# A change to a kernel

A Trainium2 kernel in raw Bass for eight cores. Each change is traced through the code before it is run; then its result is given, and at the end why.

## The inputs

From the reference program:

~~~python
kernel_name = 'mk_decoder_preln_d2_seqx_r4_fc1d6d'
~~~

The reference program's inputs, by name, type and shape, before any split over the cores:

~~~text
x: float32 [4, 512, 512]
ctx_1024: float32 [4, 512, 256]
L0_attn_weight_qkv: float32 [768, 512]
L0_attn_weight_proj: float32 [512, 512]
L0_xattn_Wq: float32 [128, 256]
L0_xattn_bq: float32 [128]
L0_xattn_Wk: float32 [128, 256]
L0_xattn_bk: float32 [128]
L0_ffn_w_gate: float32 [512, 2048]
L0_ffn_w_up: float32 [512, 2048]
L0_ffn_w_down: float32 [2048, 512]
L1_attn_Wq_down: float32 [384, 512]
L1_attn_q_ln_g: float32 [384]
L1_attn_q_ln_b: float32 [384]
L1_attn_Wq_up: float32 [3072, 384]
L1_attn_bq_up: float32 [3072]
L1_attn_Wkv_down: float32 [192, 512]
L1_attn_kv_ln_g: float32 [128]
L1_attn_kv_ln_b: float32 [128]
L1_attn_Wkv_up: float32 [4096, 128]
L1_attn_bkv_up: float32 [4096]
L1_attn_Wo: float32 [512, 2048]
L1_xattn_in_proj_w: float32 [512, 256]
L1_xattn_conv_w: float32 [512, 1, 4]
L1_xattn_conv_b: float32 [512]
L1_xattn_x_proj_w: float32 [48, 512]
L1_xattn_dt_proj_w: float32 [512, 16]
L1_xattn_dt_proj_b: float32 [512]
L1_xattn_A_log: float32 [512, 16]
L1_xattn_D: float32 [512]
L1_ffn_w1: float32 [1408, 512]
L1_ffn_w2: float32 [1408, 512]
L1_ffn_w3: float32 [512, 1408]
~~~

## The kernel

This version passes the check below. Parts that the changes do not touch are left out, as marked.

~~~python
from contextlib import ExitStack
import concourse.bass as bass
from concourse import mybir
F32 = mybir.dt.float32
F32R = mybir.dt.float32r
BF16 = mybir.dt.bfloat16
ALU = mybir.AluOpType
ACT = mybir.ActivationFunctionType
AX_X = mybir.AxisListType.X
NCORES = 8
P = 128
NB = 4
NT = 512
NP = NT // P
# ... lines 15 to 98 left out
def stage_early(nc, g):
    with ExitStack() as ctx:
# ... lines 101 to 104 left out
        s = dict(f.s, **sems("att0", "ident_load small_load x_load0 x_load1 x_load2 load0 load1 aw_load0 aw_load1 aw_load2 wo_load aw_hi aw_lo_a aw_lo_b power norm "
                             "xt_ps hi lo q_ps q_in kv_ps kv_in prod dot mx sub ex sm rc probs pv sum1 att "
                             "at_ps at_in o_ps x_add t_load0 t_load1 t_load2 t_load3 t_sum"))
        cs = sems("cross", "stats var eps rstd nmr norm xt_ps in o_ps x_add")
# ... lines 109 to 121 left out
        at = sb("att0_at", [P, KD, P])
# ... lines 123 to 175 left out
        with nc.Block() as block:
# ... lines 177 to 410 left out
            def _(dve):
# ... lines 412 to 505 left out
                for p in range(NP + 3):
                    queries, end, second, mlp = parts(p)
                    more = p + 1 < NP
                    if second:
                        stats1_of(0, p - 2, s["x_add"])
                    if mlp:
                        stats1_of(1, p - 3, cs["x_add"])
# ... lines 513 to 551 left out
                    if second:
                        dve.wait_ge(cs["o_ps"], p - 1)
                        dve.tensor_tensor(g.X[:, p - 2], g.X[:, p - 2], op[:], ALU.add).then_inc(cs["x_add"], 1)
# ... lines 555 to 567 left out
                    if end:
                        dve.wait_ge(s["o_ps"], p)
                        dve.tensor_tensor(g.X[:, p - 1], g.X[:, p - 1], op[:], ALU.add).then_inc(s["x_add"], 1)
# ... lines 571 to 573 left out
            def _(pe):
# ... lines 575 to 652 left out
                for p in range(NP + 3):
# ... lines 654 to 681 left out
                    if second:
                        pe.wait_ge(cs["in"], p - 1)
                        pe.wait_ge(s["x_add"], p - 1)
# ... lines 685 to 702 left out
                    if end:
                        pe.wait_ge(s["at_in"], p)
                        if second:
                            pe.wait_ge(cs["x_add"], p - 1)
# ... lines 707 to 719 left out
def stage_ffn0(nc, g):
    with ExitStack() as ctx:
        sb, ps, sems = tensors(nc, ctx)
        s = sems("ffn0", "wg_hi wg_lo wd_load0 wd_load1 wd_hi wd_lo gu_ps sg h a cm t1 t2 hs h_hi h_lo down o_ps x_add exp ln soft sum dt du input "
# ... lines 724 to 755 left out
        with nc.Block() as block:
# ... lines 757 to 870 left out
            def _(dve):
# ... lines 872 to 965 left out
                for t in range(NP):
                    dve.wait_ge(s["o_ps"], t + 1)
                    dve.tensor_tensor(g.X[:, t], g.X[:, t], op[t][:], ALU.add).then_inc(s["x_add"], 1)
                    d = g.down
                    dve.wait_ge(s["x_add"], t + 1)
# ... lines 971 to 1179 left out
                    pe.wait_ge(s["norm"], t + 1)
                    if t >= 2:
                        pe.wait_ge(s["lo"], t - 1)
                    for c in range(KD):
                        last = pe.transpose(tp[t % 2][:, c * P:(c + 1) * P], xn[:, t, c * P:(c + 1) * P], g.ident[:])
                    last.then_inc(s["xt"], 1)
                pe.wait_ge(s["w_lo_a"], KD // 2)
                pe.wait_ge(s["w_lo_b"], KD // 2)
                for t in range(NP):
                    pe.wait_ge(s["lo"], t + 1)
                    if t >= 2:
                        pe.wait_ge(s["d_in"], t - 1)
                    for bank, at, n in ((cp, 0, QL), (kp, QL, QK - QL)):
                        for k in range(KD):
                            last = mm3(pe, bank[t % 2][:, 0:n], [xt[:, h, k, cols(t)] for h in range(2)],
                                       [w[:, h, k * QK + at:k * QK + at + n] for h in range(2)], k == 0, k == KD - 1)
                    last.then_inc(s["d_ps"], 1)
                def turn_latents(half):
                    tiles = range(half * NOWN, (half + 1) * NOWN)
                    pe.wait_ge(s["norm2"], 2 * (tiles[-1] + 1))
                    for c in range(NCH):
                        if half:
                            pe.wait_ge(s["t_hi0"], c + 1)
                        for t in tiles:
                            last = pe.transpose(up[c][:, cols(t)], down[:, t, c * P:(c + 1) * P], g.ident[:])
                        last.then_inc(s["t_ps"], 1)
                turn_latents(0)
                pe.wait_ge(s["d_in"], NP - 1)
                for t in range(NP):
                    pe.wait_ge(s["kr"], 5 * t + 5)
                    last = pe.transpose(up[NCH][:, cols(t)], kr[:, t].rearrange("p a d -> p (a d)"), g.ident[:])
                last.then_inc(s["kr_ps"], 1)
                turn_latents(1)
def pair_load(sp, g, piece, r):
    at, size = W1_PIECES[piece]
    if r:
        sp.wait_ge(g.s[f"{piece}_lo"], W1_CHUNKS[piece] * r)
    sp.dma_start(g.raw[piece][:], g.dram["pair_w"][r, :, at:at + size]).then_inc(g.s[f"{piece}_load"], 16)
def pair_chunk(g, piece, r, h, k):
    at, size = W1_PIECES[piece]
    n = size // W1_CHUNKS[piece]
    return g.pair_w[:, r % 2, h, at + k * n:at + (k + 1) * n], g.raw[piece][:, k * n:(k + 1) * n]
def pair_hi(act, g, piece, r, k):
    out, raw = pair_chunk(g, piece, r, 0, k)
    act.wait_ge(g.s[f"{piece}_load"], 16 * (r + 1))
    act.copy(out, raw).then_inc(g.s[f"{piece}_hi"], 1)
def pair_lo(pool, g, piece, r, k):
    out, raw = pair_chunk(g, piece, r, 1, k)
    pool.wait_ge(g.s[f"{piece}_hi"], W1_CHUNKS[piece] * r + k + 1)
    lo_part(pool, out, raw, pair_chunk(g, piece, r, 0, k)[0]).then_inc(g.s[f"{piece}_lo"], 1)
def latent_heads(nc, g, s):
    with ExitStack() as ctx:
        def sb(name, shape, dt=F32):
            return ctx.enter_context(nc.sbuf_tensor(name, shape, dt))
        def ps(name, shape, dt=F32):
            return ctx.enter_context(nc.psum_tensor(name, shape, dt))
        U = 2
        rope, a_all = g.rope, g.a_all
        qn = sb("pair_qn", [P, 2, 2, NT], F32R)
        kn = sb("pair_kn", [P, 2, 2, NT], F32R)
        qr, swapped, rot = (sb(f"pair_{n}", [P, NT]) for n in ("qr", "qr_swapped", "rot"))
        qr_hi = sb("pair_qr_hi", [P, NT], F32R)
        qr1 = sb("pair_qr1", [P, 2, U, NT], F32R)
        qr2 = sb("pair_qr2", [P, 2, NT], F32R)
        v = sb("pair_v", [P, NP, 2 * DV])
        pr_ = sb("pair_probs", [P, NP, NT])
        pt = sb("pair_pt", [P, NP, NT])
        ot = sb("pair_ot", [P, 3, 2, NT], F32R)
        nmax, psum_, prec = (sb(f"pair_{n}", [P, NP]) for n in ("nmax", "psum", "prec"))
        loaded = sb("silu_loaded", [P, 1])
        AHEAD, NSTEP = CT, CT * NS
        NROW = 3
        rows_b, rows_c = sb("scan_rows_b", [P, NROW, NT]), sb("scan_rows_c", [P, NROW, HALF])
        da = sb("scan_da", [P, 2, NT])
        st = sb("scan_state", [P, 3, NT])
        sc = [ps(f"pair_s{k}", [P, NT]) for k in range(2)]
        tb = [ps(f"pair_t{k}", [P, NT]) for k in range(2)]
        gb = [ps(f"pair_g{k}", [P, NT]) for k in range(2)]
        ob = [ps(f"pair_o{k}", [P, NT]) for k in range(2)]
        KVO, OO = W1_PIECES["kv"][0], W1_PIECES["o"][0]
# ... lines 1260 to 1268 stand in the diff
            if at == 0:
                return [("v", 0, r), ("v", 1, r)]
# ... lines 1271 to 1277 stand in the diff
        FIRST = [("qr", 0, 0), ("kn", 0, 0), ("qn", 0, 0), ("kn", 1, 0), ("qn", 1, 0)]
        FILLS = FIRST + [f for r in range(PAIRS) for at in range(U * NP) for f in fills_of(r, at)]
        SPLIT = [f for f in FILLS if f[0] != "qr"]
        place = {f: n for n, f in enumerate(FILLS)}
        split_place = {f: n for n, f in enumerate(SPLIT)}
        low_place = {f: n for n, f in enumerate(f for f in SPLIT if f[0] != "v")}
        slot = lambda r, u: 2 if u else r % 2
        norm_sem = (s["norm_dve"], s["norm_act"])
        def target(kind, u):
            if kind == "v":
                return v[:, 2 * u:2 * u + 2, :]
            return (qn if kind == "qn" else kn)[:, u]
        def bank(f):
            b = gb[place[f] % 2]
            return b[:].rearrange("p (t d) -> p t d", t=2) if f[0] == "v" else b[:]
        def bias(r, c):
            return g.bias[:, r, c:c + 1]
        def bias_of(r, kind, u):
            return bias(r, {"qn": 0, "kn": 3}[kind] + u)
        def W(r, h, at, n):
            return g.pair_w[:, r % 2, h, at:at + n]
        with nc.Block() as block:
            @block.sync
            def _(sp):
                def load_rows(n):
                    if n >= NROW:
                        sp.wait_ge(s["dbu"], CT * (n - NROW + 1))
                        sp.wait_ge(s["z"], CT * (n - NROW + 1))
                    sp.dma_start(rows_b[:, n % NROW], g.bc_dram[n:n + 1].to_broadcast([P, NT])).then_inc(rows_load[n % NROW], 16)
                    sp.dma_start(rows_c[:, n % NROW], g.bc_dram[NS + n:NS + n + 1, HALF:].to_broadcast([P, HALF])).then_inc(rows_load[n % NROW], 16)
                def rotary(r):
                    half = DR // 2
                    sp.wait_ge(s["qr_in"], r + 1)
                    if r:
                        sp.wait_ge(s["rot"], r)
                    for k in range(2 * U):
                        sp.dma_start(swapped[k * half:(k + 1) * half], qr[(k ^ 1) * half:((k ^ 1) + 1) * half]).then_inc(s["qr_swap"], 16)
                    sp.wait_ge(s["qr_hi"], r + 1)
                    if r >= 2:
                        sp.wait_ge(s["s_ps"], U * NP * (r - 1))
                    for u in range(U):
                        for k in range(2):
                            sp.dma_start(qr1[k * DR:(k + 1) * DR, r % 2, u].bitcast(F32),
                                         qr_hi[u * DR:(u + 1) * DR].bitcast(F32)).then_inc(s["qr_dup"], 16)
                load_rows(0)
                load_rows(1)
                for piece in ("q", "kv"):
                    pair_load(sp, g, piece, 1)
                rotary(0)
                for piece in ("q", "kv"):
                    pair_load(sp, g, piece, 2)
                for r in range(PAIRS):
                    if r + 1 < PAIRS:
                        load_rows(2 * r + 2)
                        rotary(r + 1)
                        pair_load(sp, g, "o", r + 1)
                        load_rows(2 * r + 3)
                    if r + 3 < PAIRS:
                        for piece in ("kv", "q"):
                            pair_load(sp, g, piece, r + 3)
            @block.gpsimd
            def _(pool):
                def dbu(m):
                    n, ct = m // CT, m % CT
                    if ct == 0:
                        pool.wait_ge(rows_load[n % NROW], 32 * (n // NROW + 1))
                    if m >= 3:
                        pool.wait_ge(s["y"], m - 2)
                    pool.tensor_tensor(st[:, m % 3], g.u[:, ct], rows_b[:, n % NROW], ALU.mult).then_inc(s["dbu"], 1)
                def gate_rstd(tok):
                    rstd_of(pool, g, s, tok + 1, g.gate_mv[:, tok, 1:2], g.gate_rstd[:, tok:tok + 1])
                def step(m):
                    n, ct = m // CT, m % CT
                    if m + 1 < NSTEP:
                        dbu(m + 1)
                    own = st[:, m % 3, HALF:]
                    pool.wait_ge(s["scan"], m + 1)
                    pool.tensor_tensor(own, own, rows_c[:, n % NROW], ALU.mult).then_inc(s["z"], 1)
                    pool.wait_ge(s["z"], m + 1)
                    pool.tensor_tensor(g.y[:, ct], g.y[:, ct], own, ALU.add).then_inc(s["y"], 1)
# ... lines 1358 to 1375 left out
            def _(act):
# ... lines 1377 to 1382 left out
                def fill(f):
                    kind, u, r = f
                    act.wait_ge(s["f_ps"], place[f] + 1)
                    if kind == "qr":
# ... lines 1387 to 1391 left out
                    if kind == "v":
                        last = act.copy(target(kind, u), bank(f))
                    else:
                        last = act.activation(target(kind, u)[:, 0], bank(f), ACT.Identity, bias=bias_of(r, kind, u))
# ... lines 1396 to 1464 left out
            def _(dve):
# ... lines 1466 to 1482 left out
                def fill(f):
                    kind, u, r = f
                    if kind in ("qr", "v"):
                        return
                    dve.wait_ge(s["f_hi"], split_place[f] + 1)
                    out, hi = target(kind, u)[:, 1], target(kind, u)[:, 0]
                    dve.scalar_tensor_tensor(out=out, in0=bank(f), scalar=bias_of(r, kind, u), in1=hi.bitcast(F32),
                                             op0=ALU.add, op1=ALU.subtract).then_inc(s["f_lo"], 1)
# ... lines 1491 to 1503 left out
                def add(r, tok, out):
                    dve.wait_ge(s["w_ps"], NP * r + tok + 1)
                    if r:
                        dve.wait_ge(s["x_add"], NP * r)
                    dve.tensor_tensor(g.X[:, tok], g.X[:, tok], out[:], ALU.add).then_inc(s["x_add"], 1)
# ... lines 1509 to 1511 left out
                    dve.tensor_tensor_scan(st[:, n % 3], da[:, n % 2], st[:, n % 3], 0.0, ALU.mult, ALU.add).then_inc(s["scan"], 1)
                rotate_a(0)
                for n, f in enumerate(FIRST):
                    fill(f)
                    if n == 0:
                        scan(0)
                    if n == 3:
                        rotate_b(0)
                        scan(1)
                    if n == 4:
                        rotate_lo(0)
                        scan(2)
                for q in range(NP):
                    maximum(q, q)
                    if q:
                        normalise(q - 1, 0, q - 1)
                normalise(NP - 1, 0, NP - 1)
                scan(3)
                for r in range(PAIRS):
                    more_pairs = r + 1 < PAIRS
                    for u in range(U):
                        more = more_pairs or u < U - 1
                        for q in range(NP):
                            n = NP * (U * r + u) + q
                            at = NP * u + q
                            if r and at in add_at:
                                tok = add_at[at]
                                add(r - 1, tok, ob[out_bank[tok]])
                            if more:
                                maximum(n + NP, q)
                            if more:
                                scan(n + AHEAD)
                            if more and q:
                                normalise(n + NP - 1, (u + 1) % U, q - 1)
                            if q == 0 and r + u:
                                output(*divmod(U * r + u - 1, U))
                            if more_pairs:
                                if at == 1:
                                    rotate_a(r + 1)
                                    rotate_b(r + 1)
                                if at == 2:
                                    rotate_lo(r + 1)
                            for f in fills_of(r, at):
                                fill(f)
                        if more:
                            normalise(NP * (U * r + u + 2) - 1, (u + 1) % U, NP - 1)
                output(PAIRS - 1, U - 1)
                for tok in range(NP):
                    add(PAIRS - 1, tok, last_bank[tok])
                    dve.wait_ge(s["x_add"], NP * (PAIRS - 1) + tok + 1)
                    dve.bn_stats(g.gate_stats[:, tok, :], g.X[:, tok]).then_inc(s["stats"], 1)
                    dve.wait_ge(s["stats"], tok + 1)
                    dve.bn_aggr(g.gate_mv[:, tok, :], g.gate_stats[:, tok, :]).then_inc(s["var"], 1)
            @block.tensor
            def _(pe):
                def fill(f):
                    kind, u, r = f
                    if place[f] >= 2:
                        before = FILLS[place[f] - 2]
                        if before[0] == "qr":
                            pe.wait_ge(s["qr_in"], before[2] + 1)
                        elif before[0] == "v":
                            pe.wait_ge(s["f_hi"], split_place[before] + 1)
                        else:
                            pe.wait_ge(s["f_lo"], low_place[before] + 1)
                    piece = "q" if kind[0] == "q" else "kv"
                    pe.wait_ge(s[f"{piece}_lo"], W1_CHUNKS[piece] * (r + 1))
                    out = gb[place[f] % 2]
                    if kind == "v":
                        for half in range(2):
                            tok = (2 * u + half) * P
                            last = mm3(pe, out[:, half * 2 * DV:(half + 1) * 2 * DV], [g.ckv[:, h, tok:tok + P] for h in range(2)],
                                       [W(r, h, KVO + 2 * DN, 2 * DV) for h in range(2)])
                    elif kind == "kn":
                        last = mm3(pe, out[:], [W(r, h, KVO + u * DN, DN) for h in range(2)], [g.ckv[:, h] for h in range(2)])
                    else:
                        at = {"qn": u, "qr": 2}[kind] * P
                        for k in range(KQ):
                            last = mm3(pe, out[:], [W(r, h, k * 3 * P + at, P) for h in range(2)],
                                       [g.cq[:, h, k] for h in range(2)], k == 0, k == KQ - 1)
                    last.then_inc(s["f_ps"], 1)
                def scores(r, u, q):
                    if q == 0:
                        pe.wait_ge(s["f_lo"], low_place["qn", u, r] + 1)
                        pe.wait_ge(s["qr_dup"], DUP * (r + 1))
                        pe.wait_ge(s["qr_lo"], r + 1)
                    n = NP * (U * r + u) + q
                    if n >= 2:
                        pe.wait_ge(s["exp"], n - 1)
                    cols = slice(q * P, (q + 1) * P)
                    mm3(pe, sc[q % 2][:], [qn[:, u, h, cols] for h in range(2)], [kn[:, u, h] for h in range(2)], True, False)
                    pe.matmul(sc[q % 2][:], qr1[:, r % 2, u, cols], g.kr[:], start=False, stop=False)
                    pe.matmul(sc[q % 2][:], qr2[:, r % 2, cols], g.kr_of[u][:], start=False, stop=True).then_inc(s["s_ps"], 1)
                def project(r, tok, out, heads=range(U)):
                    if tok == 0:
                        pe.wait_ge(s["ot_lo"], U * r + heads[-1] + 1)
                        pe.wait_ge(s["o_lo"], W1_CHUNKS["o"] * (r + 1))
                    cols = slice(tok * P, (tok + 1) * P)
                    for u in heads:
                        last = mm3(pe, out[:], [ot[:, slot(r, u), h, cols] for h in range(2)],
                                   [W(r, h, OO + u * D, D) for h in range(2)], u == 0, u == U - 1)
                    if heads[-1] == U - 1:
                        last.then_inc(s["w_ps"], 1)
                def weighted(r, u, half):
                    h0 = U * r + u
                    pe.wait_ge(s["pt_in"], NP * h0 + 2 * half + 2)
                    if half == 0:
# ... lines 1619 to 1626 stand in the diff
                    if half:
                        done.then_inc(s["o_ps"], 1)
                for f in FIRST:
                    fill(f)
                for q in range(NP):
                    scores(0, 0, q)
                for r in range(PAIRS):
                    more_pairs = r + 1 < PAIRS
                    for u in range(U):
                        for q in range(NP):
                            n = NP * (U * r + u) + q
                            pe.wait_ge(norm_sem[u], NP * r + q + 1)
                            if n >= 2:
                                pe.wait_ge(s["pt_in"], n - 1)
                            for k in range(NP):
                                turned = pe.transpose(tb[q % 2][:, k * P:(k + 1) * P], pr_[:, q, k * P:(k + 1) * P], g.ident[:])
                            turned.then_inc(s["t_ps2"], 1)
                            if more_pairs or u < U - 1:
                                scores(r + (u + 1) // U, (u + 1) % U, q)
                            at = NP * u + q
                            if q == 0 and r + u:
                                weighted(*divmod(U * r + u - 1, U), 1)
                            for f in fills_of(r, at):
# ... lines 1650 to 1659 stand in the diff
                            if u and q and not more_pairs:
                                for tok in ((0,), (1, 2), (3,))[q - 1]:
                                    project(r, tok, last_bank[tok], [0])
                weighted(PAIRS - 1, U - 1, 1)
                for tok in range(NP):
                    project(PAIRS - 1, tok, last_bank[tok], [U - 1])
def stage_latent1(nc, g, down):
    with ExitStack() as ctx:
        sb, ps, sems = tensors(nc, ctx)
        s1 = sems("down", "load norm xt hi lo w_hi w_lo_a w_lo_b d_ps d_in stats var eps rstd norm2 t_ps t_mul0 t_mul1 t_hi0 t_hi1 kv_mul1 kv_hi1 t_lo gb kr kr_ps kr_hi kr_lo")
        g.s = sems("pair", "c_load a_exp consts q_load q_hi q_lo kv_load kv_hi kv_lo o_load o_hi o_lo rows0 rows1 rows2 dbu da scan z y f_ps f_hi f_lo "
                           "qr_in qr_swap rot1 rot2 rot qr_hi qr_lo qr_dup s_ps nmax exp prec norm_dve norm_act t_ps2 pt_in o_ps ot_hi ot_lo w_ps x_add stats var eps rstd")
        g.raw = {piece: sb(f"pair_raw_{piece}", [P, size]) for piece, (_, size) in W1_PIECES.items()}
        g.pair_w = sb("pair_w", [P, 2, 2, WPAIR], F32R)
        g.bias = sb("pair_bias", [P, PAIRS, 7])
        g.rope = sb("pair_rope", [P, 2, NT])
        g.a_all = sb("scan_a_all", [P, CT, NS])
        g.cq = sb("latent_cq", [P, 2, KQ, NT], F32R)
        g.ckv = sb("latent_ckv", [P, 2, NT], F32R)
        g.kr = sb("latent_kr", [P, NT], F32R)
        g.kr_of = [sb(f"latent_kr_of{u}", [P, NT], F32R) for u in range(2)]
        latent_down(nc, g, s1)
        down.close()
        latent_heads(nc, g, g.s)
def stage_last(nc, g):
    with ExitStack() as ctx:
        sb, ps, sems = tensors(nc, ctx)
        gs = sems("gate", "norm silu gated t_ps x_add")
        s = sems("ffn1", "stats var eps rstd idb a_step xq t_ps t_in g_ps u_ps sg h hmax b_step hq1 hq ht_ps ht_in o_ps x_out")
        NTILE = NOWN
        wq = sb("wq", [P, 3, KD * FF1], BF16)
        gate = sb("gate_xn", [P, NP, HALF])
        stats, mv = sb("ffn1_stats", [P, NTILE, 6]), sb("ffn1_mv", [P, NTILE, 2])
        rstd = sb("ffn1_rstd", [P, NTILE])
        idb = sb("ffn1_idb", [P, P], BF16)
        xn = sb("ffn1_xn", [P, D])
        xq = sb("ffn1_xq", [P, D], BF16)
        xt = sb("ffn1_xt", [P, KD, P], BF16)
        xm, xr, xs = (sb(f"ffn1_{n}", [P, NTILE]) for n in ("xm", "xr", "xs"))
        sizes = [(0, NT), (NT, NT), (2 * NT, FF1 - 2 * NT)]
        NBANK = len(sizes)
        hb, hm, hr, hs = sb("ffn1_hb", [P, NBANK]), *(sb(f"ffn1_{n}", [P, 1]) for n in ("hm", "hr", "hs"))
        dq = sb("ffn1_dq", [P, NTILE, 2])
        dq3 = sb("ffn1_dq3", [P, NTILE])
        sg = sb("ffn1_sg", [P, FF1])
        h = sb("ffn1_h", [P, FF1])
        hq = sb("ffn1_hq", [P, FF1], BF16)
        ht = sb("ffn1_ht", [P, KF1, P], BF16)
        gp, up = ([ps(f"ffn1_{n}{k}", [P, NT]) for k in range(NBANK)] for n in "gu")
        tp = ps("ffn1_t", [P, 2 * NT], BF16)
        op = ps("ffn1_o", [P, NT])
        turned_y = up[0:NOWN]
        mean, X = g.mean, g.X
        NA, NBS = 5, 4
        HA = 8
        HB = KF1 - HA
        with nc.Block() as block:
            @block.sync
            def _(sp):
                for n in range(3):
                    sp.dma_start(wq[:, n], g.wq_dram[n]).then_inc(g.wq_load[n], 16)
                for t in range(NTILE):
                    sp.wait_ge(s["x_out"], t + 1)
                    sp.dma_start(g.out[:, t, :], X[:, t, :]).then_inc(g.stored, 16)
                sp.wait_ge(g.stored, 16 * NTILE)
            @block.scalar
            def _(act):
                for ct in range(CT):
                    act.wait_ge(gs["norm"], ct + 1)
                    act.activation(gate[:, ct], gate[:, ct], ACT.Silu).then_inc(gs["silu"], 1)
                act.copy(idb[:], g.ident[:]).then_inc(s["idb"], 1)
                def x_in(t):
                    act.wait_ge(s["t_ps"], t + 1)
                    if t:
                        act.wait_ge(s["u_ps"], NBANK * t)
                    act.copy(xt[:], tp[:, HB * P:(HB + KD) * P].rearrange("p (c t) -> p c t", c=KD)).then_inc(s["t_in"], 1)
                def silu(t):
                    for b, (a, size) in enumerate(sizes):
                        act.wait_ge(s["g_ps"], NBANK * t + b + 1)
                        if t:
# ... lines 1740 to 1759 left out
            def _(dve):
# ... lines 1761 to 1766 left out
                def x_add(t):
                    dve.wait_ge(gs["t_ps"], t + 1)
                    dve.tensor_tensor(X[:, t, :], X[:, t, :], turned_y[t][:], ALU.add).then_inc(gs["x_add"], 1)
                def x_stats(t):
                    dve.wait_ge(gs["x_add"], t + 1)
# ... lines 1772 to 1821 left out
                x_add(0)
                x_stats(0)
                x_add(1)
# ... lines 1825 to 1835 left out
            def _(pe):
# ... lines 1837 to 1863 left out
                def up_(t):
                    if t == 0:
                        pe.wait_ge(gs["x_add"], NOWN)
# ... lines 1867 to 2012 left out
def kernel(**inputs):
# ... lines 2014 to 2019 left out
    drams = {k[3:]: nc.dram_tensor(k, t.shape, mybir.dt.from_np(t.dtype), kind="ExternalInput").ap() for k, t in maps[0].items()}
    drams["out"] = nc.dram_tensor("out_dram", (HALF, D), F32, kind="ExternalOutput").ap()
# ... lines 2022 to 2024 left out
    for core in range(NCORES):
# ... lines 2026 to 2028 left out
~~~

## The check

Each version is built for the chip and then run in the instruction-level simulator with its race detector on. The run must end, and the outputs must be finite and agree with the reference within bounds. A version can fail by a data race, a semaphore race, a deadlock, NaN or inf, wrong values, a read of memory that it has not written, or a refusal by the build. The simulator fills memory that was never written with NaN and refuses most reads of bytes that still belong to an earlier tile.

## Change 1, to the kernel above

~~~diff
--- before.py
+++ after.py
@@ -1260,9 +1260,9 @@
         rows_load = (s["rows0"], s["rows1"], s["rows2"])
         DUP, SWAP = 16 * 2 * U, 16 * 2 * U
         split_at = {1: ("q", 0), 2: ("kv", 0), 3: ("q", 1), 4: ("q", 2)}
-        project_at = {1: 0, 2: 1, 4: 2, 5: 3}
-        add_at = {2: 0, 3: 1, 5: 2, 6: 3}
-        out_bank = (1, 0, 1, 0)
+        project_at = {1: 0, 3: 1, 4: 2, 5: 3}
+        add_at = {2: 0, 4: 1, 5: 2, 6: 3}
+        out_bank = (1, 1, 0, 1)
         last_bank = gb + sc
         def fills_of(r, at):
             more = r + 1 < PAIRS
@@ -1271,7 +1271,7 @@
             if at == 1 and r == 0:
                 return [("qr", 0, 1)]
             if at in (2, 3, 5, 6) and more:
-                return [(("kn", "qn")[at in (3, 6)], at // NP, r + 1)]
+                return [(("qn", "kn")[at in (3, 6)], at // NP, r + 1)]
             if at == 7 and r + 2 < PAIRS:
                 return [("qr", 0, r + 2)]
             return []
@@ -1619,8 +1619,8 @@
                         pe.wait_ge(s["f_hi"], split_place["v", 1, r] + 1)
                         if h0:
                             pe.wait_ge(s["ot_lo"], h0)
-                        if r:
-                            pe.wait_ge(s["x_add"], NP * (r - 1) + (4 if u else 2))
+                        if r and u:
+                            pe.wait_ge(s["x_add"], NP * (r - 1) + 3)
                     cols = slice(half * HALF, (half + 1) * HALF)
                     for k in range(NP):
                         done = pe.matmul(ob[0][:, cols], v[:, k, u * DV:(u + 1) * DV], pt[:, k, cols], start=k == 0, stop=k == NP - 1)
@@ -1650,10 +1650,12 @@
                                 fill(f)
                             if r and at in project_at:
                                 tok = project_at[at]
-                                if tok >= 2:
-                                    pe.wait_ge(s["x_add"], NP * (r - 1) + tok - 1)
-                                if tok == 3:
+                                if tok == 2:
                                     pe.wait_ge(s["ot_lo"], U * r + 1)
+                                else:
+                                    before = {0: NP * (r - 1), 1: NP * (r - 1) + 1, 3: NP * (r - 1) + 2}[tok]
+                                    if before:
+                                        pe.wait_ge(s["x_add"], before)
                                 project(r - 1, tok, ob[out_bank[tok]])
                             if q == NP - 1:
                                 weighted(r, u, 0)
~~~

### Trace

1. The diff, hunk by hunk.
 - Hunk 1: `project_at` moves tok 1 from at=2 to at=3. `add_at` moves tok 1 from 3 to 4. `out_bank` goes from (1,0,1,0) to (1,1,0,1), so toks 0, 1 and 3 use `ob[1]` and tok 2 uses `ob[0]`.
 - Hunk 2: the fills at at=2,3,5,6 change from kn,qn,kn,qn to qn,kn,qn,kn. This touches `qn`, `kn`, `gb` banks, `f_ps`, `f_hi`, `f_lo` and the place tables.
 - Hunk 3: `weighted` half 0 waits on `x_add` only for r and u nonzero, at NP*(r-1)+3.
 - Hunk 4: `project` tok 2 waits `ot_lo >= U*r+1`. Toks 0, 1 and 3 wait `x_add` at NP*(r-1) plus 0, 1 and 2.

2. `ob[1]` under the new table. Take r=1: tok 0 at at=1 has `before`=0, and nothing has used the bank yet. Tok 1 at at=3 waits `x_add >= 1`, which is add tok 0 at DVE at=2. Tok 3 at at=5 waits `x_add >= 2`, add tok 1 at DVE at=4. For r=2, tok 0 waits `x_add >= 4`, which is add tok 3 of the previous round. Every reuse of `ob[1]` has its reader behind it.

3. `ob[0]`. PE order for r=1 is: at=0 `weighted(0,1,1)`; at=3 `weighted(1,0,0)`; at=4 `weighted(1,0,1)`, then project tok 2; at=7 `weighted(1,1,0)`. Does project tok 2 overwrite a head that output has not read? It waits `ot_lo >= U*r+1` = 3, the count for heads 0, 1 and 2, head 2 being (1,0). `weighted(1,1,0)` waits `x_add >= 0+3`, so add tok 2 has read the bank. For `weighted(2,0,0)`, the wait dropped for u=0 covered a project into `ob[0]`; the latest one is tok 2 at (1,at=4). `weighted(1,1,0)` already waited for its add on the same PE queue, and `ot_lo >= h0` covers the head. The removed wait is not missed.

4. Do these waits form a cycle? PE at=4 stops in project tok 2 for `ot_lo` of head (r,0). DVE at=4 runs add tok 1 (w_ps from PE at=3), maximum (scores from PE at=4, issued before the project), scan, then `output(r,0)`, whose head comes from `weighted(r,0,1)`, also issued before the project. Add tok 2 is at DVE at=5. The printed lines give no cycle.

5. `ot` slots: project(r-1) reads slot (r-1)%2 and slot 2. `output(r,0)` at at=4 writes slot r%2, and `output(r,1)` at (r+1, at=0) writes slot 2, after the projects at at<=5. The slots do not meet while in use.

6. Fill order, producer side. FILLS, SPLIT and low_place all come from `fills_of`, and the DVE, PE and (as far as printed) ACT fill by the same order. Swapping kinds keeps each place number, so `gb` parity stays the same. The PE fill's bank wait uses `low_place[before]` for both kinds. Old `qn[:,0]` and `kn[:,0]` are read by scores(r,0,*) at (r-1, at=4..7), ahead of the fills at (r, at=2,3). ACT waits for `f_ps`, and matmuls complete in program order according to the Trainium skill on TensorE. Overwriting old operands is therefore ordered.

7. Fill order, consumer side. `scores` reads `[kn[:, u, h] for h in range(2)]`, and its only wait on the split is `pe.wait_ge(s["f_lo"], low_place["qn", u, r] + 1)`. It names only qn. In FIRST, kn still precedes qn for each u, so the wait for qn counts kn as well. What about later pairs?

8. Numbers. low_place from FIRST: kn0=0, qn0=1, kn1=2, qn1=3. For r=0's loop: (qn,0,1) at at=2 is 4, (kn,0,1) at at=3 is 5, (qn,1,1) at at=5 is 6, (kn,1,1) at at=6 is 7. Scores(1,0,0) is issued at PE (0, at=4) and waits `f_lo >= 5`. The low part of (kn,0,1) is the sixth increment. Before the change qn held place 5, so the wait was `f_lo >= 6` and covered kn at place 4.

9. Does some other PE wait between the kn fill at at=3 and scores at at=4 imply that DVE's `f_lo` write happened?
 - In `weighted(0,0,0)` at at=3: `pt_in >= 2` and `f_hi` of (v,1,0), both earlier work; `ot_lo` is not waited for h0=0.
 - At at=4: `norm_sem[1] >= 1`, for softmax row (0,1,0), whose DVE call `normalise` stands at at=1. `pt_in >= 3` is for the transpose of at=2.
 - In scores: `qr_dup` and `qr_lo >= 2`; `rotate_lo(1)` stands at DVE at=2, before the fills at at=3. `exp >= 7` is the exp of score n=6, whose maximum stands at DVE at=2.
 - The fill's own bank waits look two places back. The first to name (kn,0,1) is (kn,1,1) at at=6, after scores at at=4 and at=5.
 
 The bodies of `normalise` and ACT's loop are left out, but all of these counts belong to rows handled on DVE before its at=3 fill.

10. So DVE's `scalar_tensor_tensor` writing `kn[:,0,1]` and PE's moving-operand read of `kn[:,0,1]` have no ordering. The high part, written by ACT after `f_ps`, was covered by the same `f_lo` count and is not covered by this wait now either. Merely issuing the fill matmul earlier on PE orders nothing on ACT or DVE.

11. The same gap for u=1: scores(1,1,0) at (1, at=0) waits `f_lo >= 7`, while (kn,1,1) gives the eighth. Since (kn,1,1) is filled at at=6, there is more time, but no naming wait. The pattern repeats in every later pair.

12. Weighing. The bank rotation of hunks 1, 3 and 4 holds up. The swap in hunk 2 breaks the assumption in `scores` that qn's count includes kn. The access pair is unordered from the first pair change, (0, at=4), so a race detector should report it whatever the timing. Wrong values could follow if PE really got ahead, but the race would be met first. The forecast is a data race on `kn` in SBUF.

Verdict before the run: it fails with a data race (chance of passing: 4 in 100).

### Result

The version failed with a data race.

~~~text
RaceCondition: Single-core race (core 0)
READ(pair_kn) without proper synchronization with prior op WRITE(pair_kn) which is Activation instruction #296, but this READ is only synchronized with Activation instructions through #295.
Prior Instruction I-4255 : ACT Activation wait:S[pair_f_ps]>=10 out=[dt.float32r@pair_kn_set:[[2048, 128], [1, 512]]] in=[dt.float32@pair_g1_set:[[512, 128], [1, 512]], dt.float32@pair_bias_set+10:[[56, 128], [1, 1]], 1, 0] func=ActivationFunctionType.Identity  update:S[pair_f_hi]++1
Current Instruction I-5915 :  PE Matmult wait:S[pair_exp]>=7 out=[dt.float32@pair_s0_set:[[512, 128], [1, 512]]] in=[dt.float32r@pair_kn_set:[[2048, 128], [1, 512]], dt.float32r@pair_qn_set:[[2048, 128], [1, 128]]] start_tensor_calc=True stop_tensor_calc=False tile_size=(128, 128) tile_position=(0, 0) 
~~~

## Trying a fix

Steps 7 to 10 found it. I-4255's `f_ps >= 10` and bias offset 10 identify the `("kn", 0, 1)` fill; I-5915's `exp >= 7` identifies `scores(1, 0, 0)`. Hunk 2's swap set it off. `scores` must wait for the later of both low places, which keeps the new order.

~~~diff
--- before.py
+++ after.py
@@ -1593,5 +1593,5 @@
                 def scores(r, u, q):
                     if q == 0:
-                        pe.wait_ge(s["f_lo"], low_place["qn", u, r] + 1)
+                        pe.wait_ge(s["f_lo"], max(low_place[kind, u, r] for kind in ("qn", "kn")) + 1)
                         pe.wait_ge(s["qr_dup"], DUP * (r + 1))
                         pe.wait_ge(s["qr_lo"], r + 1)
~~~

The wait becomes `f_lo >= 6` for `scores(1, 0, 0)` and 8 for `scores(1, 1, 0)`, the counts used before the change, and it covers both heads in every pair. DVE's own `f_hi` wait carries ACT's high part with it. The kn fill precedes these scores on PE, so no new cycle shows. The remaining risk is a left-out ACT or Pool wait that relies on the old fill or project order; the printed bank waits hold. Chance of passing: 86 in 100.

The patched version passed the check.

The run confirms that the wait on the later low place removes the race and that no second fault shows in the simulator; the patched version was not run on a chip. The patch cures the fault and keeps the new fill order and bank rotation. It gives up no part of the change: the waits are the old counts, 6 and 8 for pair 1. Hunks 1, 3 and 4 were not tested alone.

## Why change 1 failed

The rule comes from the code: a wait on a cumulative count covers only the fills up to the place it names. Before change 1, kn preceded qn for each head in every pair, so the count for qn included kn. The new wait also orders ACT's high part, since DVE waits `f_hi` before each `f_lo`.

On a chip the read could take stale or partial kn, since the Trainium skill's architecture overview says engines are ordered only by semaphores; not run.

The trace in hindsight. The forecast before the run was right. Steps 7, 8 and 10 decided it and hold. Step 10 put the DVE low part first; the message reports ACT's high part, which the same step named too. Step 9 rested partly on left-out `normalise` and ACT lines; the message settles that they do not order ACT's write before this read. Step 11's u=1 gap was not reported, as the check stopped earlier, and the `max` in the patched version covers it. That version keeps the new bank rotation and passes, which supports steps 2 to 5 as far as the check goes.

To carry over. When a change reorders producers that share one cumulative semaphore, recount every consumer wait that names only one of them, and check that the named place is still the last among the operands read that no other wait covers.
